# A change to a kernel

A Trainium2 kernel in raw Bass. Each change is traced through the code before it is run; then its result is given, and at the end why.

## The kernel

This version passes the check below. Parts that the changes do not touch are left out, as marked.

~~~python
from contextlib import ExitStack
import concourse.bass as bass
from concourse import mybir
F32 = mybir.dt.float32
F32R = mybir.dt.float32r
F16 = mybir.dt.float16
I32 = mybir.dt.int32
U32 = mybir.dt.uint32
ALU = mybir.AluOpType
ACT = mybir.ActivationFunctionType
AX = mybir.AxisListType
P = 128
N, D = 625, 512
TP, T = 125, 5
KC = D // P
R = 8
E = 10625
EP, EC = 125, 85
WIN = 16
NW = 40
NPAD = NW * WIN
CH = 3
CAP = CH * P
ROUNDS = -(-E // CAP)
EDGES = 87 * P
KEY = 1024
NX, F = 16, 1024
SLOTS = T * P
FC = F // P
MAXOV = (2 * N - NX) // P
TILES = NX + MAXOV
B_SELF = 32
LN_EPS = 1e-5
def build(nc, x, src, dst, edge_type, w_self, b_self, w_rel, b_rel, router_w, gate_w, up_w, down_w, out):
    ctx = ExitStack()
    with ctx:
        def sb(name, shape, dt, c=ctx):
            return c.enter_context(nc.sbuf_tensor(name, shape, dt))
        def ps(name, shape, dt, c):
            return c.enter_context(nc.psum_tensor(name, shape, dt))
        def sem(name):
            return ctx.enter_context(nc.semaphore(name))
        edges_dram = nc.dram_tensor("edges_dram", [EDGES, 2], F32).ap()
        ln2_dram = nc.dram_tensor("ln2_dram", [N, D], F32).ap()
        y_dram = nc.dram_tensor("y_dram", [TILES * P, D], F32).ap()
        ident = sb("ident", [P, P], F32)
        ident16 = sb("ident16", [P, P], F16)
        ones = sb("ones", [P, P], F32)
        x_sb = sb("x_sb", [TP, T, D], F32)
        agg_sb = sb("agg_sb", [TP, T, D], F32)
# ... lines 51 to 54 left out
        before = sb("before", [TP, TP], F16)
# ... lines 56 to 62 left out
        x_loaded = sem("x_loaded")
        edge_loaded = sem("edge_loaded")
        small_loaded = sem("small_loaded")
        edges_packed, edges_stored = sem("edges_packed"), sem("edges_stored")
        var_ready, root_ready, ln_ready = sem("var_ready"), sem("root_ready"), sem("ln_ready")
        tr_full, tr_hi, tr_lo = sem("tr_full"), sem("tr_hi"), sem("tr_lo")
        count_ready, count_full = sem("count_ready"), sem("count_full")
        zero_ready = sem("zero_ready")
        wself_loaded = sem("wself_loaded")
        self_full, self_added = sem("self_full"), sem("self_added")
        win_loaded = [sem(f"win_loaded{i}") for i in range(4)]
        onehot_ready, a_full, a_stored = sem("onehot_ready"), sem("a_full"), sem("a_stored")
        wa_loaded, wb_loaded = sem("wa_loaded"), sem("wb_loaded")
        t_full, wt_hi, wt_lo = sem("t_full"), sem("wt_hi"), sem("wt_lo")
# ... lines 77 to 102 left out
        def link(name, engine, instruction):
            steps_done[name] += 1
            instruction.then_inc(chain[name], 1)
            engine.wait_ge(chain[name], steps_done[name])
        def normalize(dve, xs, xn, nth):
# ... lines 108 to 113 left out
            link("dve", dve, i)
            v.tensor_scalar(rstd[:], meanvar[:, :, 1], LN_EPS, None, ALU.add).then_inc(var_ready, 1)
            dve.wait_ge(root_ready, nth + 1)
            link("dve", dve, v.reciprocal(rstd[:], rstd[:]))
            for t in range(T):
                v.tensor_scalar(xn[:, t], xs[:, t], meanvar[:, t, 0:1], rstd[:, t:t + 1],
                                ALU.subtract, ALU.mult).then_inc(ln_ready, 1)
        def roots(act, nth):
            act.wait_ge(var_ready, nth + 1)
            nc.scalar.activation(rstd[:], rstd[:], ACT.Sqrt).then_inc(root_ready, 1)
        with ExitStack() as g:
# ... lines 125 to 127 left out
            w_nat = sb("w_nat", [P, 2, 4, D], F32, g)
# ... lines 129 to 132 left out
            offs = sb("offs", [1, NW + 1], I32, g)
            bias = sb("bias", [B_SELF + 1, D], F32, g)
            first = sb("first", [P, 1], F32, g)
            with ExitStack() as f:
                xn = sb("xn", [TP, T, D], F32, f)
                iota_i = sb("iota_i", [P, NPAD], I32, f)
                e_src = sb("e_src", [EP, EC], I32, f)
# ... lines 140 to 158 left out
                def token_columns(a, t):
                    return a[:, :, t * TP:(t + 1) * TP]
                def turned(t):
                    return p_t[:, t, 0:KC * TP].rearrange("p (c n) -> p c n", c=KC)
                block = f.enter_context(nc.Block())
                @block.sync
                def _(sp):
                    sp.dma_start(e_src[:], src.rearrange("(p c) -> p c", p=EP)).then_inc(edge_loaded, 16)
                    sp.dma_start(e_type[:], edge_type.rearrange("(p c) -> p c", p=EP)).then_inc(edge_loaded, 16)
                    sp.wait_ge(consts_ready, 1)
                    sp.dma_start(e_dst[0:EP - 1, :], bass.AP(dst.tensor, 0, [[EC, EP - 1], [1, EC + 1]])).then_inc(edge_loaded, 16)
                    sp.dma_start(e_dst[EP - 1:EP, 0:EC], dst[(EP - 1) * EC:E].rearrange("(a b) -> a b", a=1)).then_inc(edge_loaded, 16)
                    sp.dma_start(x_sb[:], x.rearrange("(t p) d -> p t d", p=TP)).then_inc(x_loaded, 16)
                    sp.dma_start(router_sb[:], router_w).then_inc(small_loaded, 16)
                    sp.dma_start(bias[0:2 * R], b_rel).then_inc(small_loaded, 16)
                    sp.dma_start(bias[B_SELF:B_SELF + 1], b_self.rearrange("(a d) -> a d", a=1)).then_inc(small_loaded, 16)
                    sp.wait_ge(edges_packed, 1)
                    sp.wait_ge(consts_ready, 5)
                    sp.dma_start(edges_dram[0:E, :].rearrange("(p c) k -> p (c k)", p=EP),
                                 e_pack[:].rearrange("p c k -> p (c k)")).then_inc(edges_stored, 16)
                    sp.dma_start(edges_dram[E:EDGES, :].rearrange("(p c) k -> p (c k)", p=7),
                                 e_pad[:].rearrange("p c k -> p (c k)")).then_inc(edges_stored, 16)
                    for i in range(2):
                        sp.dma_start(stage_gate[:, 2 * i:2 * i + 2], gate_w[0].rearrange("(c p) f -> p c f", p=P)[:, 2 * i:2 * i + 2]
                                     ).then_inc(loaded["g"][i], 16)
                    sp.wait_ge(route_consts, 1)
                    sp.dma_start(y_dram[NX * P:TILES * P, :].rearrange("(c p) d -> p c d", p=P),
                                 zero_rows[:].unsqueeze(1).to_broadcast([P, MAXOV, D])).then_inc(later_cleared, 16)
                    sp.wait_ge(edges_stored, 32)
                    sp.wait_ge(later_cleared, 16)
                    sp.wait_ge(small_loaded, 48)
                @block.gpsimd
                def _(pool):
                    nc.gpsimd.memset(e_dst[:], 1 << 20).then_inc(consts_ready, 1)
                    nc.gpsimd.iota(iota_i[:], [[1, NPAD]], base=0, channel_multiplier=0).then_inc(consts_ready, 1)
                    nc.gpsimd.memset(ones[:], 1.0).then_inc(consts_ready, 1)
                    pool.wait_ge(consts_ready, 3)
                    nc.gpsimd.affine_select(out=ident[:], in_=ones[:], compare_op=ALU.is_equal, fill=0.0, base=0,
                                            pattern=[[-1, P]], channel_multiplier=1).then_inc(consts_ready, 1)
                    nc.gpsimd.memset(e_pad[:], -1.0).then_inc(consts_ready, 1)
                    nc.gpsimd.memset(zero_rows[:], 0.0).then_inc(route_consts, 1)
                    nc.gpsimd.memset(agg_sb[:], 0.0)
                    nc.gpsimd.memset(first[:], 1.0)
                    nc.gpsimd.affine_select(out=before[:], in_=ones[0:TP, 0:TP], compare_op=ALU.is_gt, fill=0.0, base=0,
                                            pattern=[[1, TP]], channel_multiplier=-1)
                    nc.gpsimd.tensor_copy(ones16[:], ones[0:TP, 0:TP])
                    nc.gpsimd.iota(token_id_i[:], [[TP, T]], base=0, channel_multiplier=1)
                    link("pool", pool, nc.gpsimd.iota(expert_iota_i[:], [[1, NX]], base=0, channel_multiplier=0))
                    nc.gpsimd.tensor_copy(token_id[:], token_id_i[:])
                    nc.gpsimd.tensor_copy(expert_iota[:], expert_iota_i[:])
                    pool.wait_ge(consts_ready, 5)
                    nc.gpsimd.tensor_copy(slot_iota[:], iota_i[0:TP, 0:P])
                @block.vector
                def _(dve):
                    v = nc.vector
                    dve.wait_ge(edge_loaded, 64)
                    dve.wait_ge(consts_ready, 2)
                    v.tensor_scalar(e_win[:], e_dst[:, 0:EC], 4, None, ALU.arith_shift_right)
                    v.tensor_scalar(e_in[:], e_dst[:, 0:EC], WIN - 1, None, ALU.bitwise_and)
                    v.tensor_copy(iota_row[:], iota_i[:])
                    v.tensor_scalar(win_key[:], iota_i[:, 0:NW], float(KEY), None, ALU.mult)
                    v.tensor_copy(e_pack[:, :, 1], e_src[:])
                    v.tensor_tensor(below[:, 0, :], e_dst[:, 0:EC], e_dst[:, 1:EC + 1], ALU.is_gt)
                    link("dve", dve, v.tensor_copy(win_f[:], iota_i[0:EP, 0:NW + 1]))
                    v.tensor_copy(e_winf[:], e_win[:])
                    v.tensor_reduce(counts[:, NW + 1:NW + 2], below[:, 0, :], AX.X, ALU.add)
                    link("dve", dve, v.scalar_tensor_tensor(e_key[:], e_type[:], float(WIN), e_in[:], ALU.mult, ALU.add))
                    v.scalar_tensor_tensor(e_pack[:, :, 0], e_winf[:], float(KEY), e_key[:], ALU.mult, ALU.add).then_inc(edges_packed, 1)
                    link("dve", dve, v.tensor_tensor(below[:], e_winf[:].unsqueeze(1).to_broadcast([EP, NW + 1, EC]),
                                                    win_f[:].unsqueeze(2).to_broadcast([EP, NW + 1, EC]), ALU.is_lt))
                    v.tensor_reduce(counts[:, 0:NW + 1], below[:], AX.X, ALU.add).then_inc(count_ready, 1)
                    dve.wait_ge(x_loaded, 16)
                    normalize(dve, x_sb, xn, 0)
                    dve.wait_ge(count_full, 1)
                    link("dve", dve, v.tensor_copy(crow[:], p_count[0:1, 0:NW + 2]))
                    link("dve", dve, v.tensor_tensor(cdiff[:], crow[:, 1:NW + 1], crow[:, 0:NW], ALU.subtract))
                    link("dve", dve, v.tensor_reduce(flags[:, 0:1], cdiff[:], AX.X, ALU.max))
                    link("dve", dve, v.tensor_scalar(flags[:, 1:2], flags[:, 0:1], float(CAP), None, ALU.is_gt))
                    link("dve", dve, v.tensor_tensor(flags[:, 2:3], flags[:, 1:2], crow[:, NW + 1:NW + 2], ALU.add))
                    link("dve", dve, v.tensor_scalar(flags[:, 3:4], flags[:, 2:3], 0.0, None, ALU.is_equal))
                    v.tensor_scalar(offs[:, 0:NW], crow[:, 0:NW], flags[:, 3:4], None, ALU.mult)
                    v.tensor_scalar(offs[:, NW:NW + 1], flags[:, 3:4], float(1 - ROUNDS), float(ROUNDS), ALU.mult, ALU.add)
                    for t in range(T):
                        dve.wait_ge(tr_hi, t + 1)
                        v.tensor_tensor(token_columns(xt_lo, t), turned(t), token_columns(xt_hi, t).bitcast(F32),
                                        ALU.subtract)
                @block.scalar
                def _(act):
                    s = nc.scalar
                    roots(act, 0)
                    act.wait_ge(consts_ready, 4)
                    s.copy(ident16[:], ident[:])
                    for t in range(T):
                        act.wait_ge(tr_full, t + 1)
                        s.copy(token_columns(xt_hi, t), turned(t)).then_inc(tr_hi, 1)
                @block.tensor
                def _(pe):
                    m = nc.tensor
                    pe.wait_ge(count_ready, 1)
                    pe.wait_ge(consts_ready, 4)
                    m.matmul(p_count[0:1, 0:NW + 2], ones[0:EP, 0:1], counts[:], start=True, stop=True).then_inc(count_full, 1)
                    for t in range(T):
                        pe.wait_ge(ln_ready, t + 1)
                        for dc in range(KC):
                            i = m.transpose(p_t[:, t, dc * TP:(dc + 1) * TP], xn[:, t, dc * P:(dc + 1) * P], ident[0:TP, 0:TP])
                        i.then_inc(tr_full, 1)
            with ExitStack() as f:
                win_edges = sb("win_edges", [P, 4, CH, 2], F32, f)
                key_hot = sb("key_hot", [P, 2, CH, P], F16, f)
# ... lines 268 to 276 left out
                p_h = ps("p_h", [P, 2, 512], F32, f)
                p_tr = ps("p_tr", [P, 512], F32, f)
                p_a = p_agg[:].rearrange("p t n -> p (t n)")
                p_first = [p_tr[:], p_agg[:, 4], p_h[:, 1], p_h[:, 0]]
                p_self = p_h[0:TP, 0]
                p_tr16 = p_tr[0:TP].bitcast(F16)[:, 0:T * (TP + 1)].rearrange("p (t n) -> p t n", t=T)
                rounds = nc.values_load(offs[0:1, NW:NW + 1], min_val=1, max_val=ROUNDS)
                with nc.Fori(0, rounds):
                    with nc.Block() as block:
                        @block.sync
                        def _(sp):
                            def w_load(slot, m, signal):
                                sp.dma_start(w_nat[:, slot], w_rel[m].rearrange("(c p) d -> p c d", p=P)
                                             if isinstance(m, int) else
                                             w_rel[bass.ds(m, 1)].rearrange("a (c p) d -> p (a c) d", p=P)).then_inc(signal, 16)
                            def window(q, k):
                                at = sp.value_load(offs[0:1, bass.ds(4 * q + k, 1)], min_val=0, max_val=EDGES - CAP)
                                sp.dma_start(win_edges[:, k], edges_dram[bass.ds(at, CAP), :].rearrange("(p c) k -> p c k", c=CH)
                                             ).then_inc(win_loaded[k], 16)
                            for k in range(4):
                                window(0, k)
                            sp.dma_start(w_nat[:, 1], w_self.rearrange("(c p) d -> p c d", p=P)).then_inc(wself_loaded, 16)
                            w_load(0, R, wa_loaded)
                            sp.wait_ge(t_full, KC)
                            w_load(1, 0, wb_loaded)
                            with sp.Fori(1, NW // 4) as q:
                                for k in range(4):
                                    sp.wait_ge(onehot_ready, 4 * q + k - 3)
                                    window(q, k)
                            with sp.Fori(0, R - 1) as r:
                                sp.wait_ge(t_full, 13 * r + 8)
                                w_load(0, r + R + 1, wa_loaded)
                                sp.wait_ge(t_full, 13 * r + 15)
                                w_load(1, r + 1, wb_loaded)
                        @block.vector
                        def _(dve):
                            v = nc.vector
                            v.memset(zero_row[:].bitcast(F32), 0.0).then_inc(zero_ready, 1)
                            def window(q, k):
                                dve.wait_ge(win_loaded[k], 16 * q + 16)
                                if not (isinstance(q, int) and q == 0 and k < 2):
                                    dve.wait_ge(a_full, 4 * q + k - 1)
                                for c in range(CH):
                                    v.tensor_scalar(key_hot[:, k % 2, c], iota_row[:, 0:P], win_key[:, bass.ds(4 * q + k, 1)],
                                                    win_edges[:, k, c, 0:1], ALU.add, ALU.is_equal)
                                for c in range(CH):
                                    i = v.tensor_scalar(src_hot[:, k % 2, c, 0:N], iota_row[:, 0:N], win_edges[:, k, c, 1:2], None, ALU.is_equal)
                                i.then_inc(onehot_ready, 1)
                            def w_low(slot, dc, hi, bank=p_tr[:]):
                                dve.wait_ge(wt_hi, hi)
                                v.tensor_tensor(wt_lo_sb[:, slot, dc], bank, wt_hi_sb[:, slot, dc].bitcast(F32),
                                                ALU.subtract).then_inc(wt_lo, 1)
                            def h_low(n, hi):
                                dve.wait_ge(h_hi, hi)
                                v.tensor_tensor(h_lo_sb[:, n % 2], p_h[0:TP, n % 2], h_hi_sb[:, n % 2].bitcast(F32),
                                                ALU.subtract).then_inc(h_lo, 1)
                            def self_add(t):
                                dve.wait_ge(self_full, t + 1)
                                row = agg_sb[:, bass.ds(t, 1)].rearrange("p a d -> p (a d)")
                                v.scalar_tensor_tensor(row, p_self, first[0:TP], row, ALU.mult, ALU.add).then_inc(self_added, 1)
                            def quad(q, self_tile=None):
                                for k in range(4):
                                    window(q, k)
                                    if k == 1 and self_tile is not None:
                                        self_add(self_tile)
                            def first_lows(half, slot, hi):
                                for dc in (2 * half, 2 * half + 1):
                                    w_low(slot, dc, hi + dc + 1, p_first[dc])
                            for k in range(4):
                                window(0, k)
                                if k >= 2:
                                    first_lows(k - 2, 1, 0)
                            quad(1)
                            with dve.Fori(2, T + 1) as q:
                                quad(q, q - 2)
                            for k in range(4):
                                window(T + 1, k)
                                if k == 1:
                                    self_add(T - 1)
                                if k >= 2:
                                    first_lows(k - 2, 0, KC)
                            with dve.Fori(T + 2, NW // 4) as q:
                                quad(q)
                            h_low(0, 1)
                            v.tensor_scalar(offs[:, 0:NW], offs[:, 0:NW], float(CAP), None, ALU.add)
                            def steps(r, last):
                                for n in range(2 * T):
                                    if n < 2 * T - 1 or not last:
                                        h_low(n + 1, 10 * r + n + 2)
                                    if n < KC:
                                        w_low(1, n, 8 * r + 8 + n + 1)
                                    if n >= T and n < T + KC and not last:
                                        w_low(0, n - T, 8 * r + 12 + n - T + 1)
# ... lines 370 to 373 left out
                            v.tensor_copy(degree_t[:, 0:4 * TP], p_tr[0:2 * R, 0:4 * TP])
                            v.tensor_copy(degree_t[:, 4 * TP:N], p_h[0:2 * R, 0, 0:TP]).then_inc(deg_copied, 1)
                            for t in range(T):
                                dve.wait_ge(agg_full, t + 1)
                                v.tensor_tensor(agg_sb[:, t], agg_sb[:, t], p_agg[0:TP, t], ALU.add).then_inc(agg_added, 1)
                            v.memset(first[:], 0.0)
                        @block.scalar
                        def _(act):
                            s = nc.scalar
                            def w_high(slot, dc, full, bank=p_tr[:]):
                                act.wait_ge(t_full, full)
                                s.copy(wt_hi_sb[:, slot, dc], bank).then_inc(wt_hi, 1)
                            def h_high(n, full):
                                act.wait_ge(h_full, full)
                                s.copy(h_hi_sb[:, n % 2], p_h[0:TP, n % 2]).then_inc(h_hi, 1)
                            def a_direct(r, st):
                                s.activation(lhs_a[:, st], a16[:, st, r, 0:N] if isinstance(r, int) else a16[:, st, bass.ds(r, 1), 0:N].rearrange("p a n -> p (a n)"),
                                             ACT.Copy, accum_out=degree[:, st, bass.ds(r, 1)]).then_inc(a_ready, 1)
                            def a_turned(r, dt, full):
                                act.wait_ge(t_full, full)
                                s.activation(lhs_at[:, dt].rearrange("p (t n) -> p t n", t=T), p_tr16[:, :, 0:TP], ACT.Copy,
                                             accum_out=degree[:, dt, bass.ds(r + R, 1)]).then_inc(at_ready, 1)
                            def store_counts(q, k):
                                act.wait_ge(a_full, 4 * q + k + 1)
                                c = 1024 * (k % 2)
                                s.copy(a16[:, :, :, bass.ds((4 * q + k) * WIN, WIN)],
                                       p_a[0:TP, c:c + T * P].rearrange("p (t r d) -> p t r d", t=T, r=R)).then_inc(a_stored, 1)
                            for k in range(4):
                                store_counts(0, k)
                                if k == 1:
                                    for dc in range(KC):
                                        w_high(1, dc, dc + 1, p_first[dc])
                            with act.Fori(1, T + 1) as q:
                                for k in range(4):
                                    store_counts(q, k)
                            for k in range(4):
                                store_counts(T + 1, k)
                                if k < 2:
                                    for dc in (2 * k, 2 * k + 1):
                                        w_high(0, dc, KC + dc + 1, p_first[dc])
                            h_high(0, 1)
                            with act.Fori(T + 2, NW // 4) as q:
                                for k in range(4):
                                    store_counts(q, k)
                            act.wait_ge(a_stored, NW)
                            for st in range(T):
                                a_direct(0, st)
                            def steps(r, last):
                                base = 13 * r + 8
                                g = 0
                                for n in range(2 * T):
                                    if n < 2 * T - 1 or not last:
                                        h_high(n + 1, 10 * r + n + 2)
                                    if n < KC:
                                        g += 1
                                        w_high(1, n, base + g)
                                    if n < T:
                                        g += 1
                                        a_turned(r, n, base + g)
                                    if n >= T and not last:
                                        if n < T + KC:
                                            g += 1
                                            w_high(0, n - T, base + g)
                                        a_direct(r + 1, n - T)
                            with act.Fori(0, R - 1) as r:
                                steps(r, False)
                            steps(R - 1, True)
                        @block.tensor
                        def _(pe):
                            m = nc.tensor
                            def w_turn(slot, dc, bank=p_tr[:]):
                                for oc in range(4):
                                    i = m.transpose(bank[:, oc * P:(oc + 1) * P], w_nat[:, slot, oc, dc * P:(dc + 1) * P], ident[:])
                                i.then_inc(t_full, 1)
                            def a_turn(r, dt):
                                for st in range(T):
                                    i = m.transpose(p_tr16[:, st, 0:TP],
                                                    a16[:, st, bass.ds(r, 1), dt * TP:(dt + 1) * TP].rearrange("p a n -> p (a n)"),
                                                    ident16[0:TP, 0:TP])
                                i.then_inc(t_full, 1)
                            def split_product(o, slot, t, dc, start, stop):
                                at = slice(t * TP, (t + 1) * TP)
                                m.matmul(o, xt_hi[:, dc, at], wt_hi_sb[:, slot, dc], start=start, stop=False)
                                m.matmul(o, xt_hi[:, dc, at], wt_lo_sb[:, slot, dc], start=False, stop=False)
                                return m.matmul(o, xt_lo[:, dc, at], wt_hi_sb[:, slot, dc], start=False, stop=stop)
                            def h_product(n):
                                for dc in range(KC):
                                    i = split_product(p_h[0:TP, n % 2], (n // T) % 2, n % T, dc, start=(dc == 0), stop=(dc == KC - 1))
                                i.then_inc(h_full, 1)
# ... lines 463 to 467 left out
                                    i = m.matmul(p_agg[0:TP, t], w, h_lo_sb[:, n % 2], start=False, stop=False)
                            def window(q, k):
                                pe.wait_ge(onehot_ready, 4 * q + k + 1)
                                if not (isinstance(q, int) and q == 0 and k < 2):
                                    pe.wait_ge(a_stored, 4 * q + k - 1)
                                for st in range(T):
                                    for c in range(CH):
                                        o = 1024 * (k % 2) + st * P
                                        i = m.matmul(p_a[0:TP, o:o + P], src_hot[:, k % 2, c, st * TP:(st + 1) * TP],
                                                     key_hot[:, k % 2, c], start=(c == 0), stop=(c == CH - 1))
                                i.then_inc(a_full, 1)
                            def self_quad(q, t):
                                for k in range(4):
                                    window(q, k)
                                    if k == 2:
                                        if t:
                                            pe.wait_ge(self_added, t)
                                        m.matmul(p_self, ones[B_SELF:B_SELF + 1, 0:TP], bias[B_SELF:B_SELF + 1], start=True, stop=False)
                                        split_product(p_self, 1, t, 0, start=False, stop=False)
                                        split_product(p_self, 1, t, 1, start=False, stop=False)
                                    if k == 3:
                                        split_product(p_self, 1, t, 2, start=False, stop=False)
                                        split_product(p_self, 1, t, 3, start=False, stop=True).then_inc(self_full, 1)
                            for k in range(4):
                                window(0, k)
                                if k == 1:
                                    pe.wait_ge(wself_loaded, 16)
                                    for dc in range(KC):
                                        w_turn(1, dc, p_first[dc])
                            pe.wait_ge(wt_lo, KC)
                            for t in range(T):
                                self_quad(t + 1, t)
                            for k in range(4):
                                window(T + 1, k)
                                if k == 0:
                                    pe.wait_ge(wa_loaded, 16)
                                if k == 1:
                                    pe.wait_ge(self_added, T)
                                if k < 2:
                                    w_turn(0, 2 * k, p_first[2 * k])
                                    w_turn(0, 2 * k + 1, p_first[2 * k + 1])
                            pe.wait_ge(wt_lo, 2 * KC)
                            h_product(0)
                            with pe.Fori(T + 2, NW // 4) as q:
                                for k in range(4):
                                    window(q, k)
                            pe.wait_ge(a_stored, NW)
                            pe.wait_ge(zero_ready, 1)
                            for t in range(T):
                                m.matmul(p_agg[0:TP, t], zero_row[:, 0:TP], zero_row[:], start=True, stop=False)
                            def steps(r, last):
                                for n in range(2 * T):
                                    if n < 2 * T - 1 or not last:
                                        if n + 1 == T:
                                            pe.wait_ge(wt_lo, 8 * r + 12)
                                        if n + 1 == 2 * T:
                                            pe.wait_ge(wt_lo, 8 * r + 16)
                                        h_product((n + 1) % (2 * T))
                                    if n < KC:
                                        if n == 0:
                                            pe.wait_ge(wb_loaded, 16 * r + 16)
                                            pe.wait_ge(wt_lo, 8 * r + 8)
                                        else:
                                            pe.wait_ge(at_ready, 5 * r + n)
                                        w_turn(1, n)
                                    if T <= n < T + KC and not last:
                                        if n == T:
                                            pe.wait_ge(wa_loaded, 16 * r + 32)
                                            pe.wait_ge(at_ready, 5 * r + T)
                                        else:
                                            pe.wait_ge(wt_lo, 8 * r + 12 + n - T)
                                        w_turn(0, n - T)
                                    pe.wait_ge(h_lo, 10 * r + n + 1)
                                    if n < T:
                                        pe.wait_ge(a_ready, 5 * r + n + 1)
                                    else:
                                        pe.wait_ge(at_ready, 5 * r + n - T + 1)
                                    add_messages(n)
                                    if n < T:
                                        if n < KC:
                                            pe.wait_ge(wt_lo, 8 * r + 8 + n + 1)
                                        else:
                                            pe.wait_ge(at_ready, 5 * r + n)
                                        a_turn(r, n)
# ... lines 552 to 561 left out
                            for t in range(T):
                                m.matmul(p_agg[0:TP, t], degree_t[:, t * TP:(t + 1) * TP], bias[0:2 * R],
                                         start=False, stop=True).then_inc(agg_full, 1)
                    nc.all_engine_barrier(sems_to_clear=round_sems)
        w_dram = {"g": gate_w, "u": up_w, "d": down_w}
# ... lines 567 to 611 left out
            def w_piece(k, e, i):
                w = w_dram[k][e] if isinstance(e, int) else w_dram[k][bass.ds(e, 1)].rearrange("a r f -> (a r) f")
                rows = w.shape[0] // 2
                return w[i * rows:(i + 1) * rows, :].rearrange("(c p) f -> p c f", p=P)
            def half(ap, k, i):
                c = shape[k][1] // 2
                return ap[:, i * c:(i + 1) * c]
# ... lines 619 to 631 left out
                def _(sp):
                    def load(k, e, i):
                        sp.dma_start(half(stage[k], k, i), w_piece(k, e, i)).then_inc(loaded[k][i], 16)
                    load("u", 0, 0)
                    load("u", 0, 1)
                    sp.wait_ge(ln_ready, 2 * T)
                    sp.dma_start(ln2_dram.rearrange("(t p) d -> p t d", p=TP), xn2[:]).then_inc(ln2_stored, 16)
                    load("d", 0, 0)
                    load("d", 0, 1)
                    def reload(k, e, expert):
                        for i in range(2):
                            sp.wait_ge(split_lo[k], 2 * e - 1 + i)
                            load(k, expert, i)
                    def listed(e):
                        return sp.value_load(tile_expert[0:1, bass.ds(e, 1)], min_val=0, max_val=NX - 1)
                    reload("g", 1, 1)
                    reload("u", 1, 1)
                    reload("g", 2, 2)
                    sp.wait_ge(list_ready, 1)
                    n = sp.value_load(later_tiles[:], min_val=0, max_val=MAXOV) + NX
                    with sp.Fori(1, n - 2) as e:
                        reload("u", e + 1, listed(e + 1))
                        reload("d", e, listed(e))
                        reload("g", e + 2, listed(e + 2))
                    reload("u", n - 1, listed(n - 1))
                    reload("d", n - 2, listed(n - 2))
                    reload("d", n - 1, listed(n - 1))
                @block.gpsimd
                def _(pool):
                    q = nc.gpsimd
                    def gather(e, at):
                        q.tensor_copy(column[:], slot_token[:, bass.ds(at, 1)]).then_inc(column_copied, 1)
                        pool.wait_ge(column_copied, e + 1)
                        pool.sem_inc(column_waited, 1)
                        q.indirect_dma_start(tokens[:], None, ln2_dram, bass.IndirectOffsetOnAxis(ap=column[:].bitcast(U32), axis=0)
                                             ).then_inc(tokens_loaded, 16)
                    pool.wait_ge(ln2_stored, 16)
                    pool.wait_ge(slots_ready, 1)
                    gather(0, 0)
                    pool.wait_ge(xt_full, 1)
                    gather(1, 1)
                    pool.wait_ge(list_ready, 1)
                    n = pool.value_load(later_tiles[:], min_val=0, max_val=MAXOV) + NX
                    with pool.Fori(2, n) as e:
                        pool.wait_ge(xt_full, e)
                        gather(e, pool.value_load(tile_column[0:1, bass.ds(e, 1)], min_val=0, max_val=T * NX - 1))
# ... lines 678 to 684 left out
                    def low(k, e, i):
                        dve.wait_ge(split_hi[k], 2 * e + i + 1)
                        v.tensor_tensor(half(w_lo[k][:], k, i), half(stage[k], k, i), half(w_hi[k][:], k, i).bitcast(F32),
                                        ALU.subtract).then_inc(split_lo[k], 1)
                    def x_low(e):
                        dve.wait_ge(xt_hi_ready, e + 1)
                        v.tensor_tensor(xs_lo[:].rearrange("p c n -> p (c n)"), p_x[:], xs_hi[:].rearrange("p c n -> p (c n)").bitcast(F32),
                                        ALU.subtract).then_inc(xt_lo_ready, 1)
# ... lines 693 to 698 left out
                    def h_low(e):
                        for i in range(2):
                            dve.wait_ge(ht_hi_ready, 2 * e + i + 1)
                            v.tensor_tensor(hs_lo[:, 4 * i:4 * i + 4].rearrange("p c n -> p (c n)"), p_ht[:, i * 512:(i + 1) * 512],
                                            hs_hi[:, 4 * i:4 * i + 4].rearrange("p c n -> p (c n)").bitcast(F32),
                                            ALU.subtract).then_inc(ht_lo_ready, 1)
# ... lines 705 to 711 left out
                    def wide(a):
                        return a.unsqueeze(2).to_broadcast([TP, T, NX])
# ... lines 714 to 812 left out
                    def high(k, e, i):
                        act.wait_ge(loaded[k][i], 16 * e + 16)
                        s.copy(half(w_hi[k][:], k, i), half(stage[k], k, i)).then_inc(split_hi[k], 1)
                    def x_high(e):
                        act.wait_ge(xt_full, e + 1)
                        s.copy(xs_hi[:].rearrange("p c n -> p (c n)"), p_x[:]).then_inc(xt_hi_ready, 1)
# ... lines 819 to 822 left out
                    def h_high(e):
                        for i in range(2):
                            act.wait_ge(ht_full, 2 * e + i + 1)
                            s.copy(hs_hi[:, 4 * i:4 * i + 4].rearrange("p c n -> p (c n)"), p_ht[:, i * 512:(i + 1) * 512]).then_inc(ht_hi_ready, 1)
# ... lines 827 to 970 left out
                def _(pool):
                    for t in range(T):
                        for c, signal in enumerate((first_loaded, second_loaded)):
                            nc.gpsimd.indirect_dma_start(rows[c][:, t], None, y_dram,
                                                         bass.IndirectOffsetOnAxis(ap=y_at[:, c * T + t:c * T + t + 1].bitcast(U32), axis=0)
                                                         ).then_inc(signal[t], 16)
                @block.vector
                def _(dve):
                    v = nc.vector
                    for t in range(T):
                        dve.wait_ge(first_loaded[t], 16)
                        link("dve", dve, v.scalar_tensor_tensor(x_sb[:, t], rows[0][:, t], weight[:, 0, t:t + 1], x_sb[:, t], ALU.mult, ALU.add))
                        dve.wait_ge(second_loaded[t], 16)
                        v.scalar_tensor_tensor(x_sb[:, t], rows[1][:, t], weight[:, 1, t:t + 1], x_sb[:, t], ALU.mult, ALU.add).then_inc(combined, 1)
                @block.sync
                def _(sp):
                    for t in range(T):
                        sp.wait_ge(combined, t + 1)
                        sp.dma_start(out[t * TP:(t + 1) * TP, :], x_sb[:, t]).then_inc(out_stored, 16)
                    sp.wait_ge(out_stored, 16 * T)
NAMES = ["x", "src", "dst", "edge_type_8", "L0_gnn_W_self", "L0_gnn_b_self", "L0_gnn_W_rel", "L0_gnn_b_rel",
         "L0_ffn_router_w", "L0_ffn_gate_w", "L0_ffn_up_w", "L0_ffn_down_w"]
def kernel(**inputs):
# ... lines 994 to 998 left out
    args = [nc.dram_tensor(n, a.shape, mybir.dt.from_np(a.dtype), kind="ExternalInput").ap() for n, a in arrays.items()]
    out = nc.dram_tensor("out", (N, D), F32, kind="ExternalOutput").ap()
# ... lines 1001 to 1004 left out
~~~

## The check

Each version is built for the chip and then run in the instruction-level simulator with its race detector on. The run must end, and the outputs must be finite and agree with the reference within bounds. A version can fail by a data race, a semaphore race, a deadlock, NaN or inf, wrong values, a read of memory that it has not written, or a refusal by the build. The simulator fills memory that was never written with NaN and refuses most reads of bytes that still belong to an earlier tile. The race detector takes semaphore waits and drains, with what follows from them, as order. Queue order serves between TensorE's matmuls and transposes, except in the row-tile case below; on another engine it does not order a compute instruction's write after an earlier compute instruction's read, whatever the distance. It also counts as data races, when nothing orders them, two engines on one PSUM bank and 32-partition quadrant, reads included; two matmuls from different row tiles of one tiling mode into one bank and quadrant; and two Pool instructions in which different Q7 cores both read or both write the same 16 partitions, the cores being counted from each operand's start partition. A wait on an engine's compute instruction covers its earlier compute instructions. Most reads of SBUF or PSUM bytes last written under another tensor's name are refused, padding included.

## Change 1, to the kernel above

~~~diff
--- before.py
+++ after.py
@@ -63,12 +63,13 @@
         x_loaded = sem("x_loaded")
         edge_loaded = sem("edge_loaded")
         small_loaded = sem("small_loaded")
+        first_w_loaded = sem("first_w_loaded")
         edges_packed, edges_stored = sem("edges_packed"), sem("edges_stored")
         var_ready, root_ready, ln_ready = sem("var_ready"), sem("root_ready"), sem("ln_ready")
         tr_full, tr_hi, tr_lo = sem("tr_full"), sem("tr_hi"), sem("tr_lo")
         count_ready, count_full = sem("count_ready"), sem("count_full")
         zero_ready = sem("zero_ready")
-        wself_loaded = sem("wself_loaded")
+        next_w_loaded = sem("next_w_loaded")
         self_full, self_added = sem("self_full"), sem("self_added")
         win_loaded = [sem(f"win_loaded{i}") for i in range(4)]
         onehot_ready, a_full, a_stored = sem("onehot_ready"), sem("a_full"), sem("a_stored")
@@ -133,6 +134,8 @@
             offs = sb("offs", [1, NW + 1], I32, g)
             bias = sb("bias", [B_SELF + 1, D], F32, g)
             first = sb("first", [P, 1], F32, g)
+            def load_first(sp, slot, signal):
+                sp.dma_start(w_nat[:, slot], (w_self if slot else w_rel[R]).rearrange("(c p) d -> p c d", p=P)).then_inc(signal, 16)
             with ExitStack() as f:
                 xn = sb("xn", [TP, T, D], F32, f)
                 iota_i = sb("iota_i", [P, NPAD], I32, f)
@@ -172,6 +175,8 @@
                     sp.dma_start(router_sb[:], router_w).then_inc(small_loaded, 16)
                     sp.dma_start(bias[0:2 * R], b_rel).then_inc(small_loaded, 16)
                     sp.dma_start(bias[B_SELF:B_SELF + 1], b_self.rearrange("(a d) -> a d", a=1)).then_inc(small_loaded, 16)
+                    load_first(sp, 1, first_w_loaded)
+                    load_first(sp, 0, first_w_loaded)
                     sp.wait_ge(edges_packed, 1)
                     sp.wait_ge(consts_ready, 5)
                     sp.dma_start(edges_dram[0:E, :].rearrange("(p c) k -> p (c k)", p=EP),
@@ -187,6 +192,7 @@
                     sp.wait_ge(edges_stored, 32)
                     sp.wait_ge(later_cleared, 16)
                     sp.wait_ge(small_loaded, 48)
+                    sp.wait_ge(first_w_loaded, 32)
                 @block.gpsimd
                 def _(pool):
                     nc.gpsimd.memset(e_dst[:], 1 << 20).then_inc(consts_ready, 1)
@@ -278,7 +284,6 @@
                 p_tr = ps("p_tr", [P, 512], F32, f)
                 p_a = p_agg[:].rearrange("p t n -> p (t n)")
                 p_first = [p_tr[:], p_agg[:, 4], p_h[:, 1], p_h[:, 0]]
-                p_self = p_h[0:TP, 0]
                 p_tr16 = p_tr[0:TP].bitcast(F16)[:, 0:T * (TP + 1)].rearrange("p (t n) -> p t n", t=T)
                 rounds = nc.values_load(offs[0:1, NW:NW + 1], min_val=1, max_val=ROUNDS)
                 with nc.Fori(0, rounds):
@@ -295,8 +300,6 @@
                                              ).then_inc(win_loaded[k], 16)
                             for k in range(4):
                                 window(0, k)
-                            sp.dma_start(w_nat[:, 1], w_self.rearrange("(c p) d -> p c d", p=P)).then_inc(wself_loaded, 16)
-                            w_load(0, R, wa_loaded)
                             sp.wait_ge(t_full, KC)
                             w_load(1, 0, wb_loaded)
                             with sp.Fori(1, NW // 4) as q:
@@ -308,13 +311,18 @@
                                 w_load(0, r + R + 1, wa_loaded)
                                 sp.wait_ge(t_full, 13 * r + 15)
                                 w_load(1, r + 1, wb_loaded)
+                            sp.wait_ge(t_full, 13 * (R - 1) + 8)
+                            load_first(sp, 0, next_w_loaded)
+                            sp.wait_ge(t_full, 13 * (R - 1) + 15)
+                            load_first(sp, 1, next_w_loaded)
+                            sp.wait_ge(next_w_loaded, 32)
                         @block.vector
                         def _(dve):
                             v = nc.vector
                             v.memset(zero_row[:].bitcast(F32), 0.0).then_inc(zero_ready, 1)
                             def window(q, k):
                                 dve.wait_ge(win_loaded[k], 16 * q + 16)
-                                if not (isinstance(q, int) and q == 0 and k < 2):
+                                if not (isinstance(q, int) and k < 2):
                                     dve.wait_ge(a_full, 4 * q + k - 1)
                                 for c in range(CH):
                                     v.tensor_scalar(key_hot[:, k % 2, c], iota_row[:, 0:P], win_key[:, bass.ds(4 * q + k, 1)],
@@ -330,33 +338,21 @@
                                 dve.wait_ge(h_hi, hi)
                                 v.tensor_tensor(h_lo_sb[:, n % 2], p_h[0:TP, n % 2], h_hi_sb[:, n % 2].bitcast(F32),
                                                 ALU.subtract).then_inc(h_lo, 1)
-                            def self_add(t):
-                                dve.wait_ge(self_full, t + 1)
-                                row = agg_sb[:, bass.ds(t, 1)].rearrange("p a d -> p (a d)")
-                                v.scalar_tensor_tensor(row, p_self, first[0:TP], row, ALU.mult, ALU.add).then_inc(self_added, 1)
-                            def quad(q, self_tile=None):
+                            for dc in range(KC):
+                                w_low(1, dc, dc + 1, p_first[dc])
+                            for q in range(T + 1):
                                 for k in range(4):
                                     window(q, k)
-                                    if k == 1 and self_tile is not None:
-                                        self_add(self_tile)
-                            def first_lows(half, slot, hi):
-                                for dc in (2 * half, 2 * half + 1):
-                                    w_low(slot, dc, hi + dc + 1, p_first[dc])
-                            for k in range(4):
-                                window(0, k)
-                                if k >= 2:
-                                    first_lows(k - 2, 1, 0)
-                            quad(1)
-                            with dve.Fori(2, T + 1) as q:
-                                quad(q, q - 2)
-                            for k in range(4):
-                                window(T + 1, k)
-                                if k == 1:
-                                    self_add(T - 1)
-                                if k >= 2:
-                                    first_lows(k - 2, 0, KC)
-                            with dve.Fori(T + 2, NW // 4) as q:
-                                quad(q)
+                                    if q > 0 and k == 1:
+                                        dve.wait_ge(self_full, q)
+                                        v.scalar_tensor_tensor(agg_sb[:, q - 1], p_h[0:TP, (q - 1) % 2], first[0:TP], agg_sb[:, q - 1],
+                                                               ALU.mult, ALU.add).then_inc(self_added, 1)
+                                    if q == T and k >= 2:
+                                        for dc in (2 * k - 4, 2 * k - 3):
+                                            w_low(0, dc, KC + dc + 1, p_first[dc])
+                            with dve.Fori(T + 1, NW // 4) as q:
+                                for k in range(4):
+                                    window(q, k)
                             h_low(0, 1)
                             v.tensor_scalar(offs[:, 0:NW], offs[:, 0:NW], float(CAP), None, ALU.add)
                             def steps(r, last):
@@ -376,7 +372,6 @@
                             for t in range(T):
                                 dve.wait_ge(agg_full, t + 1)
                                 v.tensor_tensor(agg_sb[:, t], agg_sb[:, t], p_agg[0:TP, t], ALU.add).then_inc(agg_added, 1)
-                            v.memset(first[:], 0.0)
                         @block.scalar
                         def _(act):
                             s = nc.scalar
@@ -398,21 +393,18 @@
                                 c = 1024 * (k % 2)
                                 s.copy(a16[:, :, :, bass.ds((4 * q + k) * WIN, WIN)],
                                        p_a[0:TP, c:c + T * P].rearrange("p (t r d) -> p t r d", t=T, r=R)).then_inc(a_stored, 1)
-                            for k in range(4):
-                                store_counts(0, k)
-                                if k == 1:
-                                    for dc in range(KC):
-                                        w_high(1, dc, dc + 1, p_first[dc])
-                            with act.Fori(1, T + 1) as q:
+                            for dc in range(KC):
+                                w_high(1, dc, dc + 1, p_first[dc])
+                            with act.Fori(0, T) as q:
                                 for k in range(4):
                                     store_counts(q, k)
                             for k in range(4):
-                                store_counts(T + 1, k)
+                                store_counts(T, k)
                                 if k < 2:
                                     for dc in (2 * k, 2 * k + 1):
                                         w_high(0, dc, KC + dc + 1, p_first[dc])
                             h_high(0, 1)
-                            with act.Fori(T + 2, NW // 4) as q:
+                            with act.Fori(T + 1, NW // 4) as q:
                                 for k in range(4):
                                     store_counts(q, k)
                             act.wait_ge(a_stored, NW)
@@ -452,7 +444,7 @@
                                                     ident16[0:TP, 0:TP])
                                 i.then_inc(t_full, 1)
                             def split_product(o, slot, t, dc, start, stop):
-                                at = slice(t * TP, (t + 1) * TP)
+                                at = bass.ds(t * TP, TP)
                                 m.matmul(o, xt_hi[:, dc, at], wt_hi_sb[:, slot, dc], start=start, stop=False)
                                 m.matmul(o, xt_hi[:, dc, at], wt_lo_sb[:, slot, dc], start=False, stop=False)
                                 return m.matmul(o, xt_lo[:, dc, at], wt_hi_sb[:, slot, dc], start=False, stop=stop)
@@ -468,7 +460,7 @@
                                     i = m.matmul(p_agg[0:TP, t], w, h_lo_sb[:, n % 2], start=False, stop=False)
                             def window(q, k):
                                 pe.wait_ge(onehot_ready, 4 * q + k + 1)
-                                if not (isinstance(q, int) and q == 0 and k < 2):
+                                if not (isinstance(q, int) and k < 2):
                                     pe.wait_ge(a_stored, 4 * q + k - 1)
                                 for st in range(T):
                                     for c in range(CH):
@@ -476,31 +468,21 @@
                                         i = m.matmul(p_a[0:TP, o:o + P], src_hot[:, k % 2, c, st * TP:(st + 1) * TP],
                                                      key_hot[:, k % 2, c], start=(c == 0), stop=(c == CH - 1))
                                 i.then_inc(a_full, 1)
-                            def self_quad(q, t):
+                            for dc in range(KC):
+                                w_turn(1, dc, p_first[dc])
+                            for t in range(T):
                                 for k in range(4):
-                                    window(q, k)
-                                    if k == 2:
-                                        if t:
-                                            pe.wait_ge(self_added, t)
-                                        m.matmul(p_self, ones[B_SELF:B_SELF + 1, 0:TP], bias[B_SELF:B_SELF + 1], start=True, stop=False)
-                                        split_product(p_self, 1, t, 0, start=False, stop=False)
-                                        split_product(p_self, 1, t, 1, start=False, stop=False)
-                                    if k == 3:
-                                        split_product(p_self, 1, t, 2, start=False, stop=False)
-                                        split_product(p_self, 1, t, 3, start=False, stop=True).then_inc(self_full, 1)
+                                    window(t, k)
+                                    if k == 0:
+                                        if t == 0:
+                                            pe.wait_ge(wt_lo, KC)
+                                        if t >= 2:
+                                            pe.wait_ge(self_added, t - 1)
+                                        m.matmul(p_h[0:TP, t % 2], ones[B_SELF:B_SELF + 1, 0:TP], bias[B_SELF:B_SELF + 1], start=True, stop=False)
+                                    i = split_product(p_h[0:TP, t % 2], 1, t, k, start=False, stop=(k == KC - 1))
+                                i.then_inc(self_full, 1)
                             for k in range(4):
-                                window(0, k)
-                                if k == 1:
-                                    pe.wait_ge(wself_loaded, 16)
-                                    for dc in range(KC):
-                                        w_turn(1, dc, p_first[dc])
-                            pe.wait_ge(wt_lo, KC)
-                            for t in range(T):
-                                self_quad(t + 1, t)
-                            for k in range(4):
-                                window(T + 1, k)
-                                if k == 0:
-                                    pe.wait_ge(wa_loaded, 16)
+                                window(T, k)
                                 if k == 1:
                                     pe.wait_ge(self_added, T)
                                 if k < 2:
@@ -508,7 +490,7 @@
                                     w_turn(0, 2 * k + 1, p_first[2 * k + 1])
                             pe.wait_ge(wt_lo, 2 * KC)
                             h_product(0)
-                            with pe.Fori(T + 2, NW // 4) as q:
+                            with pe.Fori(T + 1, NW // 4) as q:
                                 for k in range(4):
                                     window(q, k)
                             pe.wait_ge(a_stored, NW)
@@ -532,7 +514,7 @@
                                         w_turn(1, n)
                                     if T <= n < T + KC and not last:
                                         if n == T:
-                                            pe.wait_ge(wa_loaded, 16 * r + 32)
+                                            pe.wait_ge(wa_loaded, 16 * r + 16)
                                             pe.wait_ge(at_ready, 5 * r + T)
                                         else:
                                             pe.wait_ge(wt_lo, 8 * r + 12 + n - T)
~~~

### Trace

1. The hunks, in order.
   - Semaphores: `first_w_loaded` is added, and `wself_loaded` becomes `next_w_loaded` in the same place.
   - `load_first` is defined: slot 1 takes `w_self`, slot 0 takes `w_rel[R]`.
   - The first block issues both loads into `w_nat` and waits for 32.
   - `p_self` goes; `p_h[0:TP, t % 2]` takes over (two banks in turn).
   - The round's SP code loses the two opening loads and gains two at its end, behind `t_full` 99 and 106.
   - DVE `window` changes its guard from `q == 0 and k < 2` to any Python int `q` with `k < 2`. The quads become `range(T + 1)` unrolled, then a loop from 6. The lows of slot 1 move to the front, and `memset(first)` goes.
   - ACT does `w_high(1, ...)` first, then loops 0 to 4, then quad 5, then 6 to 9.
   - PE: `at` becomes `bass.ds`, and the guard changes as on DVE. `w_turn(1, ...)` moves to the front, the self product is spread one `dc` per window, and the `wa_loaded` count drops by 16.

2. Does every `w_nat` byte arrive before PE reads it? `sp.wait_ge(first_w_loaded, 32)` closes the first block for two DMAs of 16 each. The Trainium skill's page "DMA: Bandwidth & Descriptors" says only the full increment shows that the data landed; 32 for both is full. `w_nat` lives in `g`, so its name and storage persist. Closed for the first round.

3. Are the reloads at the end safe against reads of `w_nat`? `t_full` is 8 after both opening turns, and each full step adds 4 + 5 + 4 = 13. With R = 8, slot 0 was last read at r = 6, giving 8 + 91 = 99, the awaited 13*7+8. In the last step the order is w0, a0, w1, a1, w2, a2, w3, so slot 1 is finished at 99 + 7 = 106, the awaited 13*7+15. `sp.wait_ge(next_w_loaded, 32)` then finishes the pair before the barrier. Closed.

4. Does `wa_loaded` still match? The opening load of slot 0 no longer signals it, so the load for r = 0 brings 16, which `16 * r + 16` awaits. For r = 6 it is 112 after seven loads. `round_sems` is left out; no claim is made about how it names its members.

5. Is the start free of a cycle? PE turns four chunks into `p_tr`, `p_agg` bank 4 and the two `p_h` banks without a wait, ACT copies them at `t_full` 1 to 4, and DVE subtracts at `wt_hi` 1 to 4. PE's window(0,0) needs `onehot_ready` 1, and DVE gives that after the lows. SP loads the first four windows before `sp.wait_ge(t_full, KC)`. No cycle.

6. The `p_h` banks alternate. t = 0 and t = 1 write after `wt_lo` 4. t = 2 reuses bank 0 after `self_added` 1, which DVE gives at q = 1, k = 1 after `self_full` 1. t = 4 awaits 3. At quad 5, `pe.wait_ge(self_added, T)` stands before the turns into `p_h` at k = 1. At k = 0 only `p_tr` and `p_agg` bank 4 are used, both drained through `wt_lo` 4. Closed.

7. Is the new window guard on DVE sound? Take q = 0. Windows 0 and 1 fill `key_hot` and `src_hot` slots 0 and 1 for the first time. Window(0,2) refills slot 0 after `a_full` 1, and window(0,3) refills slot 1 after `a_full` 2. Now window(1,0), with q a Python int and k = 0, skips `dve.wait_ge(a_full, 3)`. It writes `key_hot[:, 0]`, which PE reads in window(0,2) and whose completion is `a_full` 3.

8. Could another wait supply `a_full` 3? The remaining wait is `win_loaded[0]` at 32. SP issued that DMA after `onehot_ready` 4*1+0-3 = 1 and `t_full` 4; neither follows from PE finishing window 2. DVE's last earlier wait in the chain is `a_full` 2. The self addition's `self_full` 1 comes only after window(1,1). So DVE's write of slot 0 is unordered with PE's read. Window(1,1) likewise skips `a_full` 4 for slot 1.

9. Is PE's side covered? PE window(1,0) writes `p_a` columns 0 to 639, banks 0 and 1 of `p_agg`, the place of window(0,2). The dropped wait is `a_stored` 3. What stands before is `a_stored` 2 at window(0,3), and `onehot_ready` 5, which by step 8 carries nothing about ACT's third store. At t = 1 no `self_added` wait is made, and `wt_lo` 4 was earlier. ACT's `store_counts(0, 2)` reads those banks after `a_full` 3 with nothing holding PE back. That is a write over counts still being read, and also two engines on one bank and quadrant, which the Trainium skill's page "PSUM — Partial Sum Buffer" says the hardware does not arbitrate.

10. Do later trips recover? At t = 2, k = 0 the `self_added` wait stands after `window(t, k)`, so window(2,0) also lacks `a_stored` 7. The same holds up to quad 5. From q = 6 on, q is a loop value and the waits return. So the unordered pairs lie in quads 1 to 5, at k = 0 and 1.

11. What does dropping `v.memset(first[:], 0.0)` do? `first` stays 1.0, so each further round would add the self product again. `offs[:, NW]` is 1 round when the destinations are sorted and no window exceeds 384 edges, otherwise 28. The inputs are not printed beyond their names, so this fault depends on them; with one round it is harmless.

12. Operands: `bass.ds(t * TP, TP)` with int t selects the same 125 columns, `h_product` included. The self addition reads one PSUM tensor, `p_h`, plus SBUF operands. Nothing here looks refusable.

13. Weighing: the missing `a_full` and `a_stored` waits for quads 1 to 5 leave pairs unordered on every schedule, on `key_hot`, `src_hot` and the `p_agg` banks. They are met in the first round, ahead of any extra-round value fault from `first`. The forecast is a data race, first around window(1,0).

Verdict before the run: it fails with a data race (chance of passing: 3 in 100).

### Result

The version failed with a data race.

~~~text
RaceCondition: Single-core race (core 0)
WRITE(key_hot) without proper synchronization with prior op READ(key_hot) which is PE instruction #87, but this WRITE is only synchronized with PE instructions through #71.
Prior Instruction I-1288 :  PE Matmult out=[dt.float32@p_agg_set+512:[[2560, 125], [1, 128]]] in=[dt.float16@key_hot_set:[[768, 128], [1, 128]], dt.float16@src_hot_set+500:[[3840, 128], [1, 125]]] start_tensor_calc=True stop_tensor_calc=False tile_size=(128, 128) tile_position=(0, 0) 
Current Instruction I-489 : DVE TensorScalarPtr wait:S[win_loaded0]>=32 out=[dt.float16@key_hot_set:[[768, 128], [1, 128]]] in=[dt.float16@iota_row_set:[[640, 128], [1, 128]], dt.float32@win_key_set+4:[[40, 128], [1, 1]], dt.float32@win_edges_set:[[24, 128], [1, 1]]] op0=AluOpType.add reverse0=False op1=AluOpType.is_equal reverse1=False apply_transpose=False is_tensor_scalar_addr=False is_scalar_tensor_tensor=False is_tensor_tensor_scan=False negate_second_output=False 
~~~

## Trying a fix

Step 7 found it. DVE I-489, waiting only for `win_loaded0` at 32, is window(1,0); PE #87, with offsets 512 and 500, is window(0,2) at st = 4, c = 0. PE #71 ends window(0,1), `a_full` 2. Steps 9 and 11 name the PE guard and `first`, also mended.

~~~diff
--- before.py
+++ after.py
@@ -323,5 +323,5 @@
                             def window(q, k):
                                 dve.wait_ge(win_loaded[k], 16 * q + 16)
-                                if not (isinstance(q, int) and k < 2):
+                                if not (isinstance(q, int) and q == 0 and k < 2):
                                     dve.wait_ge(a_full, 4 * q + k - 1)
                                 for c in range(CH):
@@ -373,4 +373,5 @@
                                 dve.wait_ge(agg_full, t + 1)
                                 v.tensor_tensor(agg_sb[:, t], agg_sb[:, t], p_agg[0:TP, t], ALU.add).then_inc(agg_added, 1)
+                            v.memset(first[:], 0.0)
                         @block.scalar
                         def _(act):
@@ -461,5 +462,5 @@
                             def window(q, k):
                                 pe.wait_ge(onehot_ready, 4 * q + k + 1)
-                                if not (isinstance(q, int) and k < 2):
+                                if not (isinstance(q, int) and q == 0 and k < 2):
                                     pe.wait_ge(a_stored, 4 * q + k - 1)
                                 for st in range(T):
~~~

Window(1,0) now awaits `a_full` 3 on DVE and `a_stored` 3 on PE, and quads 1 to 5 follow suit. Both counts come from window(0,2), which needs nothing later, so no cycle arises. The restored memset follows `agg_full`, which PE gives after `self_added` 5, so the reads of `first` are ordered before it. Bank turns and reload counts hold by the trace; the left-out `round_sems` and lines around it remain the main risk. Chance of passing: 88 in 100.

The patched version passed the check.

The run confirms that the three hunks together pass; it was not run on a chip. The guards cure the fault, adding only the order that slot and bank reuse needs. The patch gives up the widened exemption for quads 1 to 5 and keeps the preloads, the two `p_h` banks and the spread self product. Neither the PE guard nor the `first` memset was tested alone, and whether the inputs bring a second round stays open.

## Why change 1 failed

The deciding rule is the check's: a write needs semaphore order after another engine's read. In the kernel before the change, `q == 0` exempted only the first fills of the two slots.

A chip can meet this fault and compute wrong values. The Trainium skill's architecture page says engines run in parallel and calls unsynchronised access to one memory a real hazard. Its PSUM page reports errors and wrong data for the PE and ACT collision.

The trace in hindsight. The forecast was right, and steps 7 and 8 decided it and hold.

Step 9's pair on `p_agg` is sound by the code, but no run reported it: the first run stopped earlier, and the patched version restores both guards together. Step 11's second fault, the dropped `v.memset(first[:], 0.0)`, was not shown by a run either; the patched version restores the line. Whether the test's inputs take a second round stays open. Step 4 left the naming in `round_sems` open, a left-out line; the patched version keeps the new semaphore name, and no failure came of it in the simulator.

To carry over. When a loop over double-buffered windows is unrolled with Python ints, check any `isinstance(q, int)` guard for which trips now skip their reuse wait, and compute what each engine's earlier waits already order before each refill that skips it.
